# Gated memory attention block followed by product-key expert feed-forward, with layer norms

A Trainium2 kernel in raw Bass, and a series of changes to it. Each change is traced through the code, then its result is given.

Tiles of 128 tokens pass through a 15-stage software pipeline: every compute engine runs `pipeline(body)`, and `t[k]` is the tile that stands at stage `k` in a step. SyncE loads weights and hidden states, TensorE turns the weights and makes all products in PSUM, ScalarE evicts banks and evaluates exponentials and Silu, VectorE normalises, selects and weighs experts, and Pool forms key sums, reciprocal roots and candidate sums. The setup is numbered by the `SET_` constants: TensorE raises `s_set_ps` once a step is in its bank, and ScalarE raises `s_set_sb` once it has read that bank. Buffers such as `sums`, `picked`, `prob` and the PSUM banks are reused from tile to tile. Counting semaphores order these reuses, with some waits left out while `steady` is true.

## The inputs

The reference program's inputs, by name, type and shape:

~~~text
L0_attn_hidden_states: float32 [8, 2048, 256]
L0_attn_w_q: float32 [256, 256]
L0_attn_w_k: float32 [256, 256]
L0_attn_w_v: float32 [256, 256]
L0_attn_w_o: float32 [256, 256]
L0_attn_gate: float32 [1]
L0_attn_memory: float32 [256, 256]
L0_attn_memory_norm: float32 [256]
L0_ffn_W_up: float32 [1024, 256]
L0_ffn_W_down: float32 [256, 1024]
L0_ffn_W_q: float32 [512, 256]
L0_ffn_keys: float32 [4, 64, 2, 64]
L0_ffn_down_embed: float32 [1024, 256]
L0_ffn_up_embed: float32 [1024, 256]
~~~

## The kernel

This version passes the check below. Parts that the changes do not touch are left out, as marked.

~~~python
import concourse.bass as bass
from concourse import mybir
from contextlib import ExitStack
import math
def sandwich_kernel(nc, hidden, w_q, w_k, w_v, w_o, gate, memory, memory_norm,
                    W_up, W_down, W_rq, keys, down_embed, up_embed, out):
    fp32 = mybir.dt.float32
    ALU = mybir.AluOpType
    ACT = mybir.ActivationFunctionType
    AX = mybir.AxisListType
    BATCH, SEQ, D = hidden.shape
    P = 128
    DC = D // P
    DX = D + 2
    TILES = BATCH * SEQ // P
    CHUNKS = SEQ // P
    INNER = W_up.shape[0]
    IC = INNER // P
    HEADS, NKEYS, SIDES, KDIM = keys.shape
    GROUPS = SIDES * HEADS
    EXPERTS = down_embed.shape[0]
    EC = EXPERTS // P
    XIN = EXPERTS // NKEYS
    TOP = 8
    HALF = 512
    BLOCK = 32
    BLOCKS = P // BLOCK
    LAST_IN = EXPERTS - 1
    NEAR, WIDE = 2, 2
    FAR = TOP - NEAR
    NCAND = NEAR * TOP + FAR * WIDE
    LN_EPS = 1e-5
    EPS = 1e-6
    SLOTS = 8
    MID_SLOTS = 10
    EPS_COL = math.sqrt(D * LN_EPS)
    CONSTS = 14
    WARM = 9
    KEEP = 4
    PAIRS = GROUPS // 2
    FIRST_X = 6
    EARLY = 3
    LATE = TILES - 2
    TOPS = 3
    PAIRED = 12
    AHEAD = (10, 14)
    TURNED = 4
# ... lines 48 to 50 left out
    with ctx:
        def sb(name, shape, dt=fp32):
            return ctx.enter_context(nc.sbuf_tensor(name, shape, dt))
        def sem(name):
            return ctx.enter_context(nc.semaphore(name))
# ... lines 56 to 97 left out
        NC = HEADS * NCAND
# ... lines 99 to 105 left out
        w_way = nc.dram_tensor("w_way", [2, P, EXPERTS], fp32).ap()
        sk_blocks = sb("sk_blocks", [P, D])
        sk_way = nc.dram_tensor("sk_way", [2, P, D], fp32).ap()
        xn1_blocks = sb("xn1_blocks", [P, D])
        xn1_way = nc.dram_tensor("xn1_way", [2, D, P], fp32).ap()
        xn2_blocks = sb("xn2_blocks", [P, D])
        xn2_way = nc.dram_tensor("xn2_way", [2, D, P], fp32).ap()
# ... lines 113 to 121 left out
        wq_in, wk_in, wv_in, wo_in, mem_in, woT, memT = (
            sums[:, :, :, :].rearrange("p h x y -> p (h x y)")[:, n * DC * D:(n + 1) * DC * D].rearrange("p (c n) -> p c n", n=D)
            for n in range(7))
        wup_in = wexp[:, 0:2, :].rearrange("p h n -> p (h n)").rearrange("p (c n) -> p c n", n=D)
        wdown_in = (w_blocks[:, :], g_parts[:, :, :, :].rearrange("p i c t -> p (i c t)"))
        keys_in = (sums[0:NKEYS, :, :, :].rearrange("p h x y -> p (h x y)")[:, 7 * DC * D:7 * DC * D + GROUPS * KDIM]
                   .rearrange("p (s h n) -> p s h n", s=SIDES, n=KDIM))
        keysT = scores[:, :, :].rearrange("p (m g) n -> p m (g n)", g=2)
        warm = picked[:, 0, 0:2 * P]
        row_in = hT[0:1, 0, :, :].rearrange("p c n -> p (c n)")[:, 0:1 + D]
        de_in = prob[:, 0:2, :].rearrange("p h n -> p (h n)").rearrange("p (c n) -> p c n", n=D)
        wrq_in = prob[:, 2, :].rearrange("p (c n) -> p c n", n=D)
        banks = ctx.enter_context(nc.psum_tensor("banks", [P, 8, HALF], fp32))
        bank = [banks[:, n, :] for n in range(8)]
        turn_ps = bank[0][:, 0:D].rearrange("p (c n) -> p c n", n=P)
        qk_ps = bank[1]
        last_ps = [bank[n].rearrange("p (c n) -> p c n", n=P) for n in (0, 3)]
        mem_ps = bank[2][:, 0:DX]
        ds_ps = banks[:, 1:3, 0:DX]
        den_ps = banks[:, 2:4, D]
        def two_tiles(b):
            return b.rearrange("p (c t n) -> p c t n", t=2, n=P)
# ... lines 144 to 159 left out
        s_first_q = sem("first_pair_q_sigma")
        s_last_ps = sem("last_weights_turned")
        s_last_sums = sem("last_weights_summed")
        s_early_ps = sem("early_turned")
        s_early_sb = sem("early_evicted")
        s_const = sem("constants_ready")
        s_warm = sem("warm_up_filled")
        s_set_ps = sem("setup_in_psum")
        s_set_sb = sem("setup_evicted")
        s_gate = sem("gate_steps")
        s_gate_in = sem("gate_in")
        s_passed = sem("waits_passed")
        s_mem_x = sem("memory_norm_in")
# ... lines 173 to 268 left out
        LN_X, LN_O, LN_M, LN_Y = range(4)
        def wait(eng, s, value, most=None):
            value = value if most is None else min(value, most)
            if value > 0:
                eng.wait_ge(s, value)
        def moved(eng, sems, t, dmas, most=TILES, first=0):
            if first <= t < most:
                eng.wait_ge(sems[t % 2], 16 * dmas * len([u for u in range(first, t + 1) if u % 2 == t % 2]))
        def early(eng, kind, t):
            if (kind, t) in TURN:
                eng.wait_ge(s_early_sb, TURN[kind, t] + 1)
        def loaded(eng, t):
            if t < FIRST_X:
                eng.wait_ge(s_first_x[t], 16)
            else:
                eng.wait_ge(s_x_loaded, 16 * (t + 1 - FIRST_X))
        def alone(eng):
            eng.sem_inc(s_passed, 1)
        STAGES = 15
        KEPT = TILES - BATCH
        def pipeline(body):
            for step in range(TILES + STAGES - 1):
                body([t if 0 <= t < TILES else None for t in range(step, step - STAGES, -1)],
                     STAGES + SLOTS <= step < KEPT)
        def sig_k(t, c):
            return sig[:, 0, c, t % 2, :]
        def sig_q(t, c):
            return sig[:, q_buffer(t), c, t % 2, :]
        def q_buffer(t):
            return 1 if t < PAIRED else 1 + ((t - PAIRED) // 2 + 1) % 2
        def pair_of(t):
            return t // 2 * 2 % 4
        def ahead(t, stage):
            for lead in range(len(AHEAD) + 1):
                u = t[stage - lead]
                if u is not None and u not in AHEAD and len([a for a in AHEAD if a < u]) == lead:
                    return u
            return None
        def up_done(step):
            return step - 9
        def hidden_at(t):
            return t // 2 * 2 + 2 if paired_up(t) else t + 1
        def paired_up(t):
            return PAIRED <= t < LATE
        def y_bank(t):
            return bank[{TILES - 3: 5, TILES - 2: 1, TILES - 1: 2}.get(t, 4)][:, 0:D]
        def weights(t):
            return prob if t == TILES - 1 else wexp
        def seq_of(t):
            return t % BATCH
        def chunk_of(t):
            return t // BATCH
        def square_blocks(w):
            return [w[:, rc, dc * P:(dc + 1) * P] for dc in range(DC) for rc in range(DC)]
        def tall_blocks(w, dc, half):
            return [w[:, rc, dc * P:(dc + 1) * P] for rc in range(4 * half, 4 * half + 4)]
        def flat(wT):
            return wT.rearrange("p c n -> p (c n)")
        def head(x, h):
            return x[:, h, :, :].rearrange("p x y -> p (x y)")
        def per_head(x, width):
            return x.unsqueeze(2).broadcast_to([P, HEADS, width])
        parts = [(dc, half, slice(half * HALF, (half + 1) * HALF)) for dc in range(DC) for half in range(2)]
        SET_WQ, SET_WK, SET_GATE, SET_WO, SET_MEM_T, SET_WVO, SET_MEM, SET_KEYS = range(8)
        SET_UP = SET_KEYS + 1
        SET_ROUTE = SET_UP + len(parts)
        SET_DE = SET_ROUTE + DC
        SET_DOWN = SET_DE + len(parts)
        SET_ALL = SET_DOWN + IC // 2
        SET_BANK = (4, 5, 6, 7, 4, 5, 6, 7) + (4, 5, 6, 7) + (4, 5) + (6, 7, 4, 0) + (4, 0, 4, 0)
        SETUP = {SET_WQ: (s_wq_in, square_blocks(wq_in), flat(wqT[:, :, :])),
# ... lines 340 to 347 left out
        def setup_bank(n):
            return bank[SET_BANK[n]]
        turns = (("xn1", 0), ("xn1", 1), ("sk", 0), ("xn1", 2), ("sk", 1), ("xn2", 0), ("sk", 2), ("xn2", 1), ("xn2", 2),
                 ("xn2", LATE), ("xn2", LATE + 1))
        TURN = {turn: n for n, turn in enumerate(turns)}
        GATE_SUM, GATE_ALL = 1, 6
        CENT_PARTS = 4
        CENT_UE = 2 + CENT_PARTS
        block = ctx.enter_context(nc.Block())
        @block.sync
        def _(sp):
            def first_x(t):
                sp.dma_start(x_in[:, t % SLOTS, :], x_tiles[:, chunk_of(t), seq_of(t), :]).then_inc(s_first_x[t], 16)
            def weight(dst, src, s_in):
                sp.dma_start(dst[:, :, :], src.rearrange("(c p) n -> p c n", p=P)).then_inc(s_in, 16)
# ... lines 363 to 370 left out
            weight(mem_in, memory, s_mem_in)
            weight(wv_in, w_v, s_wv_in)
            first_x(3)
            for dc in range(DC):
                sp.dma_start(mem_x[:, dc, D:D + 1],
                             memory_norm[dc * P:(dc + 1) * P].rearrange("(p a) -> p a", a=1)).then_inc(s_mem_x, 16)
            sp.dma_start(keys_in[:, :, :, :], keys.rearrange("h k s n -> k s h n")).then_inc(s_keys_in, 16)
            weight(wup_in, W_up, s_wup_in)
            first_x(4)
            sp.dma_start(wrq_in[:, :, :], W_rq.rearrange("(m n) d -> n m d", n=P)).then_inc(s_wrq_in, 16)
            first_x(5)
            weight(de_in, down_embed, s_de_in)
            for dc in range(DC):
                sp.dma_start(wdown_in[dc], W_down[dc * P:(dc + 1) * P, :]).then_inc(s_wdown_in, 16)
            weight(ue, up_embed, s_ue_in)
            def gather(dst, way, s_in):
                for j in range(BLOCKS):
                    sp.dma_start(dst[j * BLOCK:(j + 1) * BLOCK, :, :],
                                 way.rearrange("(i q) (j n) -> j q i n", q=BLOCK, j=BLOCKS)[j]).then_inc(s_in, 16)
            def scatter(way, blocks, s_out):
                for i in range(BLOCKS):
                    sp.dma_start(way.rearrange("(k q) t -> q k t", q=BLOCK)[:, :, i * BLOCK:(i + 1) * BLOCK],
                                 blocks[i * BLOCK:(i + 1) * BLOCK, :].rearrange("q (k t) -> q k t", t=BLOCK)).then_inc(s_out, 16)
            def turned_in(dst, way, s_in):
                sp.dma_start(dst, way.rearrange("(c p) n -> p c n", p=P)).then_inc(s_in, 16)
            def xn1_out(x):
                wait(sp, s_xn1_blocks_turned, x + 1 - EARLY)
                moved(sp, s_xn1_blocks_in, x - 2, 1, TILES, EARLY)
                scatter(xn1_way[x % 2, :, :], xn1_blocks, s_xn1_blocks_out[x % 2])
            def xn1_in(x):
                moved(sp, s_xn1_blocks_out, x, BLOCKS, TILES, EARLY)
                wait(sp, s_v_in_psum, x + 1 - TURNED)
                turned_in(xn1T[:, :, x % TURNED, :], xn1_way[x % 2, :, :], s_xn1_blocks_in[x % 2])
# ... lines 404 to 452 left out
        def _(pool):
            nc.gpsimd.memset(ident[:, :], 0.0).then_inc(s_const, 1)
            nc.gpsimd.memset(causal[:, :], 1.0).then_inc(s_const, 1)
            nc.gpsimd.memset(minus_half[:, :], -0.5).then_inc(s_const, 1)
            nc.gpsimd.memset(ones_row[:, :], 1.0).then_inc(s_const, 1)
            nc.gpsimd.memset(v_one[:, :, D:DX], 1.0).then_inc(s_const, 1)
            nc.gpsimd.memset(mem_x[:, :, DX - 1:DX], 0.0).then_inc(s_const, 1)
            nc.gpsimd.memset(zero[:, :], 0.0).then_inc(s_const, 1)
            nc.gpsimd.memset(mix[:, D:], EPS_COL).then_inc(s_const, 1)
            nc.gpsimd.memset(y_sb[:, D:], EPS_COL).then_inc(s_const, 1)
            nc.gpsimd.memset(centring[:, :, :], -1.0 / D).then_inc(s_const, 1)
            nc.gpsimd.memset(scores[:, :, :], 0.0).then_inc(s_const, 1)
            pool.wait_ge(s_const, CONSTS - 3)
            nc.gpsimd.affine_select(out=ident[:, :], in_=ident[:, :], compare_op=ALU.not_equal, fill=1.0, base=0,
                                    pattern=[[-1, P]], channel_multiplier=1).then_inc(s_const, 1)
            nc.gpsimd.affine_select(out=causal[:, :], in_=causal[:, :], compare_op=ALU.is_ge, fill=0.0, base=0,
                                    pattern=[[1, P]], channel_multiplier=-1).then_inc(s_const, 1)
            nc.gpsimd.affine_select(out=centring[:, :, :], in_=centring[:, :, :], compare_op=ALU.not_equal, fill=1.0 - 1.0 / D,
                                    base=0, pattern=[[P, DC], [-1, D]], channel_multiplier=1).then_inc(s_const, 1)
            pool.wait_ge(s_const, CONSTS)
            def centre_ue(parts):
                n = EC // CENT_PARTS
                for part in parts:
                    if part == 0:
                        pool.wait_ge(s_ue_cent, 1)
                        nc.gpsimd.tensor_scalar(ue_sum[:, :], ue_sum[:, :], 1.0 / D, None, ALU.mult).then_inc(s_ue_cent, 1)
                        pool.wait_ge(s_ue_cent, 2)
                    w, rows = ue[:, part * n:(part + 1) * n, :], ue_sum[:, part * n:(part + 1) * n]
                    nc.gpsimd.tensor_tensor(w, w, rows.unsqueeze(2).broadcast_to([P, n, D]), ALU.subtract).then_inc(s_ue_cent, 1)
            def zero_states():
                for b in range(BATCH):
                    nc.gpsimd.memset(state[:, b, :, :], 0.0).then_inc(s_state_zero, 1)
            def power(n, m):
                return nc.gpsimd.tensor_tensor(rstd[:, n, m:m + 1], var_eps[:, n, m:m + 1], minus_half[:, :], ALU.pow)
            def pairs(x, y):
                for a0, na, nb, at0 in ((0, NEAR, TOP, 0), (NEAR, FAR, WIDE, NEAR * TOP)):
                    yield (slice(at0, at0 + na * nb), nb,
                           x[:, :, a0:a0 + na].unsqueeze(3).broadcast_to([P, HEADS, na, nb]),
                           y[:, :, 0:nb].unsqueeze(2).broadcast_to([P, HEADS, na, nb]))
            def candidates(kind, cols, nb):
                return (cand[:, :, kind * NCAND + cols.start:kind * NCAND + cols.stop]
                        .rearrange("p h (a b) -> p h a b", b=nb))
            def key_sums(k):
                return nc.gpsimd.tensor_tensor(sums[:, k, :, :],
                                               scores[:, k, 0:XIN].unsqueeze(2).broadcast_to([P, XIN, NKEYS]),
                                               scores[:, HEADS + k, :].unsqueeze(1).broadcast_to([P, XIN, NKEYS]),
                                               ALU.add)
            def body(t, steady):
# ... lines 501 to 505 left out
                if t[9] is not None:
                    pool.wait_ge(s_cand_exp_ready, t[9] + 1)
                    pool.wait_ge(s_cand_mask_ready, t[9] + 1)
                    nc.gpsimd.tensor_tensor(cprob[:, :, :], cmask[:, :, :], cdif[:, :, 0:NCAND], ALU.mult).then_inc(s_cand_prob_ready, 1)
                    key_sums(2).then_inc(s_head_2_sums_ready, 1)
                if t[10] is not None:
                    if t[10] < TILES - 1:
                        pool.wait_ge(s_head_pairs_summed, 16 * (t[10] + 1))
                        pool.dma_start(wexp[:, HEADS - 1, :], wexp[:, 1, :], accum_op=ALU.add).then_inc(s_heads_summed, 16)
                if t[13] is not None:
                    pool.wait_ge(s_y_var_eps, t[13] + 1)
                    power(LN_Y, t[13] % 2).then_inc(s_y_rstd, 1)
                if t[9] is not None:
                    pool.wait_ge(s_cand_prob_ready, t[9] + 1)
                    pool.wait_ge(s_softmax_inverses, t[9] + 1)
                    nc.gpsimd.tensor_tensor(z_last[:, :].rearrange("p (h n) -> p h n", h=HEADS), cprob[:, :, :],
                                            per_head(rz[:, t[9] % 2, :], NCAND), ALU.mult).then_inc(s_last_expert_in_ready, 1)
                if t[7] is not None:
                    pool.wait_ge(s_x_mid_var_eps, t[7] + 1)
                    power(LN_M, t[7] % 2).then_inc(s_x_mid_rstd, 1)
                if t[9] is not None:
                    if t[9] == 0:
                        centre_ue((0, 1))
                    if t[9] == 1:
                        centre_ue((2, 3))
                    pool.wait_ge(s_head_0_weights_ready, t[9] + 1)
                    pool.wait_ge(s_last_expert_weight, t[9] + 1)
                    nc.gpsimd.tensor_tensor(weights(t[9])[:, 0, LAST_IN:], weights(t[9])[:, 0, LAST_IN:], w_last[:, t[9] % 2:t[9] % 2 + 1], ALU.add).then_inc(s_last_expert_added, 1)
                if t[8] is not None:
                    pool.wait_ge(s_route_scores_ready, t[8] + 1)
                    key_sums(0).then_inc(s_head_0_sums_ready, 1)
                    pool.wait_ge(s_top_keys, t[8] + 1)
                    for kind in range(2):
                        for cols, nb, x, y in pairs(top[:, kind, :, :], top[:, 2, :, :]):
# ... lines 540 to 542 left out
                if x is not None:
                    pool.wait_ge(s_x_var_eps, x + 1)
                    power(LN_X, x % 2).then_inc(s_x_rstd, 1)
                    if x + 1 in AHEAD:
                        pool.wait_ge(s_x_var_eps, x + 2)
                        power(LN_X, (x + 1) % 2).then_inc(s_x_rstd, 1)
                    if x == 1:
                        zero_states()
                if t[9] is not None:
                    if t[9] < TILES - 1:
                        pool.wait_ge(s_last_expert_added, t[9] + 1)
                        pool.wait_ge(s_head_2_weights_ready, t[9] + 1)
                        pool.wait_ge(s_head_3_weights_ready, t[9] + 1)
                        pool.wait_ge(s_head_1_weights_ready, t[9] + 1)
                        pool.dma_start(wexp[:, 1::2, :], wexp[:, 0::2, :], accum_op=ALU.add).then_inc(s_head_pairs_summed, 16)
                if t[8] is not None:
                    pool.wait_ge(s_best_ready, t[8] + 1)
                    nc.gpsimd.tensor_tensor(cdif[:, :, :], cand_best[:, :, NCAND:], per_head(best[:, :, 0], NCAND + TOP),
                                            ALU.subtract).then_inc(s_differences_ready, 1)
                    nc.gpsimd.tensor_tensor(neg_max[:, t[8] % 2, :], zero[:, :], best[:, :, 0], ALU.subtract).then_inc(s_neg_max_ready, 1)
                    key_sums(1).then_inc(s_head_1_sums_ready, 1)
            pipeline(body)
        @block.tensor
        def _(pe):
            pe.wait_ge(s_warm, 1)
            for _ in range(WARM):
                nc.tensor.matmul(qk_ps[:, 0:P], warm[:, 0:P], warm[:, P:], start=True, stop=True)
            pe.wait_ge(s_const, CONSTS)
            def free_bank(n, turns=0):
                if n == SET_MEM:
                    pe.wait_ge(s_gate, GATE_SUM)
                wait(pe, s_early_sb, turns)
                for m in range(n - 1, -1, -1):
                    if SET_BANK[m] == SET_BANK[n]:
                        pe.wait_ge(s_set_sb, m + 1)
                        break
                return setup_bank(n)
            def turn_weight(n, turns=0, loads=1):
                s_in, blocks, _ = SETUP[n]
                b = free_bank(n, turns)
                pe.wait_ge(s_in, 16 * loads)
                for k, w in enumerate(blocks):
                    last = nc.tensor.transpose(b[:, k * P:(k + 1) * P], w, ident[:, :])
                last.then_inc(s_set_ps, 1)
# ... lines 587 to 593 left out
            def turn_wo():
                turn_centred(SET_WO, 1, [[wo_in[:, c, m * P:(m + 1) * P] for c in range(DC)] for m in range(DC)])
            def turn_wdown(pair, turns):
                turn_centred(SET_DOWN + pair, DC, [[wdown_in[c][:, i * P:(i + 1) * P] for c in range(DC)]
                                                   for i in (2 * pair, 2 * pair + 1)], turns)
# ... lines 599 to 603 left out
                                                start=(mc == 0), stop=(mc == DC - 1))
                last.then_inc(s_set_ps, 1)
            def turn_keys():
                b = free_bank(SET_KEYS)
                pe.wait_ge(s_keys_in, 16)
                for side in range(SIDES):
                    for h in range(0, HEADS, 2):
                        m = (side * HEADS + h) // 2
                        last = nc.tensor.transpose(b[:, m * NKEYS:(m + 1) * NKEYS], keys_in[:, side, h:h + 2, :].rearrange("p h n -> p (h n)"),
                                                   ident[0:NKEYS, 0:NKEYS])
                last.then_inc(s_set_ps, 1)
            def make_route():
                pe.wait_ge(s_wrq_in, 16)
                pe.wait_ge(s_set_sb, SET_KEYS + 1)
                for dc in range(DC):
                    b = free_bank(SET_ROUTE + dc)
                    for m in range(PAIRS):
                        last = nc.tensor.matmul(b[:, m * P:(m + 1) * P], wrq_in[:, m, dc * P:(dc + 1) * P],
                                                keysT[:, m, :], start=True, stop=True)
                    last.then_inc(s_set_ps, 1)
            def keep_warm(out):
                for _ in range(KEEP):
                    nc.tensor.matmul(out[:, 0:D], ident[:, :], wqT[:, 0, :], start=True, stop=True)
            def turn(kind, t, block):
                n = TURN[kind, t]
                wait(pe, s_early_sb, n)
                for c in range(DC):
                    last = nc.tensor.transpose(turn_ps[:, c, :], block(c), ident[:, :])
                last.then_inc(s_early_ps, 1)
            def turn_xn(kind, xn, s_ready, t):
                pe.wait_ge(s_ready, t + 1)
                turn(kind, t, lambda c: xn[:, c * P:(c + 1) * P])
# ... lines 636 to 638 left out
            nc.tensor.matmul(free_bank(SET_GATE)[:, 0:1 + D], ones_row[:, :], row_in[:, :],
                             start=True, stop=True).then_inc(s_set_ps, 1)
            def product(out, chunks, lhs, rhs, start=True, stop=True):
                for c in range(chunks):
                    last = nc.tensor.matmul(out, lhs(c), rhs(c), start=(start and c == 0), stop=(stop and c == chunks - 1))
                return last
# ... lines 645 to 651 left out
            def add_turned(h, s_ready, value):
                pe.wait_ge(s_ready, value)
                for c in range(EC):
                    last = nc.tensor.matmul(last_ps[c // 4][:, c % 4, :], prob[:, h, c * P:(c + 1) * P], ident[:, :],
                                            start=(h == 0 and c % 4 == 0), stop=(h > 0 and c % 4 == 3))
                last.then_inc(s_last_ps, 1)
            def y_hidden(t):
                pe.wait_ge(s_hidden_1_ready, hidden_at(t))
                pe.wait_ge(s_hidden_0_ready, hidden_at(t))
                y_free(t)
                product(y_bank(t), IC, lambda c: hT[:, t % 4, c, :], lambda c: wdownT[:, c, :], stop=False).then_inc(s_y_hidden_in_psum, 1)
# ... lines 663 to 675 left out
            def two_tile_q_or_k(dst, w, t):
                for ec in range(DC):
                    last = product(two_tiles(dst)[:, ec, :, :], DC, lambda c: w[:, c, ec * P:(ec + 1) * P],
                                   lambda c: xn1T[:, c, t % TURNED:t % TURNED + 2, :])
                return last
            def body(t, steady):
# ... lines 682 to 769 left out
                if t[9] is not None:
                    if t[9] == 0:
                        pe.wait_ge(s_set_sb, SET_DOWN)
                    if not steady:
                        wait(pe, s_head_2_selected, t[9])
                    product(d_ps[0], DC, lambda c: xn2T[:, c, t[9] % TURNED, :], lambda c: deT[:, c, 0:HALF]).then_inc(s_down_0_in_psum, 1)
                if t[7] is not None:
                    pe.wait_ge(s_v_ready, t[7] + 1)
                    if t[7] >= BATCH:
                        product(num_ps, DC, lambda c: sig_q(t[7], c), lambda c: state[:, seq_of(t[7]), c, :], stop=False)
                    if t[7] == 0:
                        pe.wait_ge(s_set_sb, SET_MEM_T + 1)
                        times_wo(SET_MEM, memT)
                        turn_keys()
                        pe.wait_ge(s_mem_x, 16 * DC)
                        pe.wait_ge(s_set_sb, SET_MEM + 1)
                    wait(pe, s_hidden_0_ready, up_done(t[7] + 7), TILES)
                    product(mem_ps, DC, lambda c: sig_q(t[7], c), lambda c: mem_x[:, c, :]).then_inc(s_mem_in_psum, 1)
                    if t[7] == 3:
                        turn_wdown(1, TURN['xn2', 1] + 1)
                    if t[7] == 4:
                        turn_wdown(2, 0)
                        turn_wdown(3, TURN['xn2', 2] + 1)
                    if t[7] == 4:
                        keep_warm(d_ps[1])
                    if t[12] == 0:
                        pe.wait_ge(s_set_sb, SET_ALL)
                        y_hidden(0)
                    pe.wait_ge(s_v_ready, t[7] + 1)
                    pe.wait_ge(s_scores_masked, t[7] + 1)
                    nc.tensor.matmul(num_ps, at[:, :], v_one[:, t[7] % 2, :], start=t[7] < BATCH, stop=True).then_inc(s_num_in_psum, 1)
                    if t[7] == 0:
                        turn('sk', 0, lambda c: sig_k(0, c))
                    if t[7] == 1:
                        turn('sk', 1, lambda c: sig_k(1, c))
                    if t[7] == 2:
                        pe.wait_ge(s_set_sb, SET_DOWN)
                        turn('sk', 2, lambda c: sig_k(2, c))
                if t[9] is not None:
                    product(d_ps[1], DC, lambda c: xn2T[:, c, t[9] % TURNED, :], lambda c: deT[:, c, HALF:]).then_inc(s_down_1_in_psum, 1)
                if t[8] is not None:
                    early(pe, 'sk', t[8])
                    moved(pe, s_sk_blocks_in, t[8], BLOCKS, KEPT, EARLY)
                    wait(pe, s_mix_memory_part, t[8] + 2, TILES)
                    if not steady:
                        wait(pe, s_hidden_0_ready, up_done(t[8] + 8), TILES)
                    if t[8] < KEPT:
                        for c in range(DC):
                            last = nc.tensor.matmul(ds_ps[:, c, :], sk_nat[:, t[8] % 2, :, c], v_one[:, t[8] % 2, :], start=True, stop=True)
                        last.then_inc(s_state_add_in_psum, 1)
                    if t[8] == 3:
                        pe.wait_ge(s_set_sb, SET_ALL)
                        keep_warm(bank[0])
                if t[12] is not None:
                    if 0 < t[12] < TILES - 1:
                        pe.wait_ge(s_hidden_1_ready, hidden_at(t[12]))
                        pe.wait_ge(s_hidden_0_ready, hidden_at(t[12]))
                        if not steady:
                            y_free(t[12])
                        product(y_bank(t[12]), IC, lambda c: hT[:, t[12] % 4, c, :], lambda c: wdownT[:, c, :], stop=False).then_inc(s_y_hidden_in_psum, 1)
                    if t[12] == TILES - 2:
# ... lines 831 to 835 left out
        def _(act):
            def evict(first, last):
                for n in range(first, last):
                    act.wait_ge(s_set_ps, n + 1)
                    nc.scalar.copy(SETUP[n][2], setup_bank(n)).then_inc(s_set_sb, 1)
            def evict_wvo():
                act.wait_ge(s_gate, GATE_ALL)
                act.wait_ge(s_set_ps, SET_WVO + 1)
                nc.scalar.activation(flat(wvo[:, :, :]), setup_bank(SET_WVO), ACT.Copy, scale=gates[:, 1:2]).then_inc(s_set_sb, 1)
            def evict_mem():
                act.wait_ge(s_set_ps, SET_MEM + 1)
                nc.scalar.activation(mem_x[:, :, 0:D], setup_bank(SET_MEM).rearrange("p (c n) -> p c n", n=D), ACT.Copy,
                                     scale=gates[:, 0:1]).then_inc(s_set_sb, 1)
            def evict_keys():
                act.wait_ge(s_const, CONSTS)
                act.wait_ge(s_set_ps, SET_KEYS + 1)
                turned = setup_bank(SET_KEYS)[:, 0:PAIRS * NKEYS].rearrange("p (m n) -> p m n", n=NKEYS)
                nc.scalar.copy(keysT[0:KDIM, :, 0:NKEYS], turned[0:KDIM, :, :])
                nc.scalar.copy(keysT[KDIM:, :, NKEYS:], turned[KDIM:, :, :]).then_inc(s_set_sb, 1)
            def evict_route():
                for dc in range(DC):
                    act.wait_ge(s_set_ps, SET_ROUTE + dc + 1)
                    nc.scalar.copy(route[:, dc, :], setup_bank(SET_ROUTE + dc)).then_inc(s_set_sb, 1)
            def turned(kind, t, dst):
                n = TURN[kind, t]
                act.wait_ge(s_early_ps, n + 1)
                nc.scalar.copy(dst[:, t % 2, :, :].rearrange("p n c -> p c n") if kind == 'sk' else dst[:, :, t % TURNED, :], turn_ps).then_inc(s_early_sb, 1)
            evict(SET_WQ, SET_WK + 1)
            act.wait_ge(s_set_ps, SET_GATE + 1)
            nc.scalar.activation(gtmp[:, 0:1], setup_bank(SET_GATE)[:, 0:1], ACT.Exp, scale=-1.0).then_inc(s_set_sb, 1)
            def hidden(t, half):
                s_up, s_ready = ((s_up_0_in_psum, s_hidden_0_ready), (s_up_1_in_psum, s_hidden_1_ready))[half]
# ... lines 868 to 875 left out
            def pair_of_free(t):
                return t // 2 * 2 - 2
            def body(t, steady):
# ... lines 879 to 982 left out
                if t[9] is not None:
                    if t[9] == 0:
                        act.wait_ge(s_route_scores_in_psum, 2)
                        nc.scalar.copy(flat(scores), sc_ps[:, :]).then_inc(s_route_scores_ready, 1)
                    if t[9] == 1:
                        act.wait_ge(s_route_scores_in_psum, 3)
                        nc.scalar.copy(flat(scores), sc_ps[:, :]).then_inc(s_route_scores_ready, 1)
                    if t[9] == 2:
                        act.wait_ge(s_route_scores_in_psum, 4)
                        nc.scalar.copy(flat(scores), sc_ps[:, :]).then_inc(s_route_scores_ready, 1)
                    if t[9] < TILES - 1:
                        wait(act, s_head_pairs_summed, 16 * t[9])
                    act.wait_ge(s_head_0_weighed, t[9] + 1)
                    nc.scalar.activation(weights(t[9])[:, 0, :], prob[:, 0, :], ACT.Silu).then_inc(s_head_0_weights_ready, 1)
                    if t[9] == TILES - 1:
                        act.wait_ge(s_head_1_weighed, TILES)
                        nc.scalar.activation(prob[:, 1, :], prob[:, 1, :], ACT.Silu).then_inc(s_head_1_weights_ready, 1)
                    act.wait_ge(s_last_expert_in_ready, t[9] + 1)
                    act.wait_ge(s_last_down_ready, t[9] + 1)
                    nc.scalar.activation(z_last[:, :], z_last[:, :], ACT.Silu, scale=last_down[:, t[9] % 2:t[9] % 2 + 1],
                                         accum_out=w_last[:, t[9] % 2:t[9] % 2 + 1]).then_inc(s_last_expert_weight, 1)
                    act.wait_ge(s_head_2_weighed, t[9] + 1)
                    nc.scalar.activation(weights(t[9])[:, 2, :], prob[:, 2, :], ACT.Silu).then_inc(s_head_2_weights_ready, 1)
                if t[12] is not None:
                    act.wait_ge(s_y_in_psum, t[12] + 1)
                    wait(act, s_x_out_ready, t[12])
                    nc.scalar.copy(y_sb[:, 0:D], y_bank(t[12])).then_inc(s_y_ready, 1)
                if t[8] is not None:
                    if t[8] not in range(1, 4):
                        act.wait_ge(s_route_scores_in_psum, t[8] + 1)
                        nc.scalar.copy(flat(scores), sc_ps[:, :]).then_inc(s_route_scores_ready, 1)
                    if t[8] == 0:
                        evict(SET_DE, SET_DE + len(parts))
            pipeline(body)
        @block.vector
        def _(dve):
            nc.vector.memset(warm, 1.0).then_inc(s_warm, 1)
            def gates_from_sums():
                dve.wait_ge(s_set_sb, SET_GATE + 1)
                nc.vector.reduce_sum(gtmp[:, 2:3], setup_bank(SET_GATE)[:, 1:1 + D], axis=AX.X).then_inc(s_gate, 1)
                nc.vector.tensor_scalar(gtmp[:, 1:2], gtmp[:, 0:1], 1.0, None, ALU.add).then_inc(s_gate, 1)
                dve.wait_ge(s_gate, 2)
                nc.vector.reciprocal(gtmp[:, 0:1], gtmp[:, 1:2]).then_inc(s_gate, 1)
                nc.vector.tensor_scalar(gtmp[:, 3:4], gtmp[:, 2:3], EPS, None, ALU.is_ge).then_inc(s_gate, 1)
                dve.wait_ge(s_gate, 4)
                nc.vector.tensor_tensor(gates[:, 0:1], gtmp[:, 0:1], gtmp[:, 3:4], ALU.mult).then_inc(s_gate, 1)
                nc.vector.tensor_scalar(gates[:, 1:2], gtmp[:, 0:1], -1.0, 1.0, ALU.mult, ALU.add).then_inc(s_gate, 1)
            def blocks(x):
                return x.rearrange("p (c j q) -> p j c q", j=BLOCKS, q=BLOCK)
            def turned_blocks(x, chunks):
                return x[:, :].rearrange("p (j t c) -> p j c t", j=BLOCKS, c=chunks)
            def turned_chunks(x):
                return x[:, :].rearrange("p (c j t) -> p j c t", j=BLOCKS, c=DC)
            def sigma(dst, exp, relu):
                return nc.vector.scalar_tensor_tensor(dst, two_tiles(exp), 1.0, two_tiles(relu), ALU.min, ALU.add)
            def normed(dst, src, n, m):
                return nc.vector.tensor_scalar(dst, src, mv[:, n, m, 0:1], rstd[:, n, m:m + 1], ALU.subtract, ALU.mult)
            def x_stats(x):
                loaded(dve, x)
                nc.vector.bn_stats(stats[:, LN_X, x % 2, :], x_in[:, x % SLOTS, :]).then_inc(s_x_stats, 1)
            def x_moments(x):
                dve.wait_ge(s_x_stats, x + 1)
                nc.vector.bn_aggr(mv[:, LN_X, x % 2, :], stats[:, LN_X, x % 2, :]).then_inc(s_x_moments, 1)
            def x_eps(x):
                dve.wait_ge(s_x_moments, x + 1)
                nc.vector.tensor_scalar(var_eps[:, LN_X, x % 2:x % 2 + 1], mv[:, LN_X, x % 2, 1:2], LN_EPS, None, ALU.add).then_inc(s_x_var_eps, 1)
            def xn1_made(x):
                normed(xn1[:, :], x_in[:, x % SLOTS, :], LN_X, x % 2).then_inc(s_xn1_ready, 1)
            def xn1_turned(x):
                dve.wait_ge(s_xn1_ready, x + 1)
                moved(dve, s_xn1_blocks_out, x - 1, BLOCKS, TILES, EARLY)
                nc.vector.transpose(turned_chunks(xn1_blocks), blocks(xn1[:, :])).then_inc(s_xn1_blocks_turned, 1)
            def body(t, steady):
# ... lines 1056 to 1058 left out
                if t[10] is not None:
# ... lines 1060 to 1062 left out
                    nc.vector.scalar_tensor_tensor(picked[:, 1, :], head(sums, 3), best[:, 3, TOP - 1:TOP], down,
                                                   ALU.is_ge, ALU.mult).then_inc(s_head_3_selected, 1)
                if t[8] is not None:
                    dve.wait_ge(s_x_mid_stats, t[8] + 1)
                    nc.vector.bn_aggr(mv[:, LN_M, t[8] % 2, :], stats[:, LN_M, t[8] % 2, :]).then_inc(s_x_mid_moments, 1)
                    dve.wait_ge(s_x_mid_moments, t[8] + 1)
                    nc.vector.tensor_scalar(var_eps[:, LN_M, t[8] % 2:t[8] % 2 + 1], mv[:, LN_M, t[8] % 2, 1:2], LN_EPS, None, ALU.add).then_inc(s_x_mid_var_eps, 1)
                if t[10] is not None:
                    dve.wait_ge(s_head_2_sums_ready, t[10] + 1)
                    nc.vector.scalar_tensor_tensor(picked[:, 0, :], head(sums, 2), best[:, 2, TOP - 1:TOP], down,
                                                   ALU.is_ge, ALU.mult).then_inc(s_head_2_selected, 1)
                if t[7] is not None:
                    if t[7] == PAIRED:
                        dve.wait_ge(s_first_q_exp, 1)
                        sigma(sig[:, q_buffer(PAIRED), :, :, :], first_q_ps, first_q).then_inc(s_first_q, 1)
                    if t[7] < TILES - 1:
                        dve.wait_ge(s_exp_qk_ready, t[7] + 1)
                        if t[7] < PAIRED:
                            nc.vector.scalar_tensor_tensor(sig[:, 0:2, :, t[7] % 2, :].rearrange("p s c n -> p (s c) n"),
                                                           qk_ps.rearrange("p (c n) -> p c n", n=P), 1.0, rqk[:, :, :],
                                                           ALU.min, ALU.add).then_inc(s_sigma_ready, 1)
                        else:
                            dst = sig[:, 0, :, :, :] if t[7] % 2 == 0 else sig[:, q_buffer(t[7] + 1), :, :, :]
                            sigma(dst, qk_ps, flat(rqk)).then_inc(s_sigma_ready, 1)
                if t[10] is not None:
                    dve.wait_ge(s_head_2_prob_ready, t[10] + 1)
                    dve.wait_ge(s_head_2_selected, t[10] + 1)
                    nc.vector.scalar_tensor_tensor(prob[:, 2, :], picked[:, 0, :], rz[:, t[10] % 2, 2:3], prob[:, 2, :],
                                                   ALU.mult, ALU.mult).then_inc(s_head_2_weighed, 1)
                if t[8] is not None:
                    if t[8] == 1:
# ... lines 1094 to 1200 left out
                if t[9] is not None:
# ... lines 1202 to 1212 left out
                    nc.vector.scalar_tensor_tensor(prob[:, 1, :], picked[:, 1, :], rz[:, t[9] % 2, 1:2], prob[:, 1, :],
                                                   ALU.mult, ALU.mult).then_inc(s_head_1_weighed, 1)
                for lead, a in enumerate(AHEAD):
                    if t[3 - lead] == a:
# ... lines 1217 to 1226 left out
                if t[7] is not None:
                    dve.wait_ge(s_mix_rstd, t[7] + 1)
                    nc.vector.scalar_tensor_tensor(x_mid[:, t[7] % MID_SLOTS, :], mix[:, 0:D], rstd[:, LN_O, t[7] % 2:t[7] % 2 + 1],
                                                   x_in[:, t[7] % SLOTS, :], ALU.mult, ALU.add).then_inc(s_x_mid_ready, 1)
                    if t[7] == 1:
                        dve.wait_ge(s_ue_in, 16)
                        nc.vector.reduce_sum(ue_sum[:, :], ue[:, :, :], axis=AX.X).then_inc(s_ue_cent, 1)
                if t[9] is not None:
                    dve.wait_ge(s_head_0_selected, t[9] + 1)
                    dve.wait_ge(s_head_0_prob_ready, t[9] + 1)
                    nc.vector.scalar_tensor_tensor(prob[:, 0, :], picked[:, 0, :], rz[:, t[9] % 2, 0:1], prob[:, 0, :],
                                                   ALU.mult, ALU.mult).then_inc(s_head_0_weighed, 1)
                    nc.vector.tensor_tensor(cmask[:, :, :], cand_out, per_head(best[:, :, TOP - 1], NCAND), ALU.is_ge).then_inc(s_cand_mask_ready, 1)
                x = ahead(t, 4)
                if x is not None and x + 1 not in AHEAD:
                    if 1 <= x <= EARLY:
                        dve.wait_ge(s_early_ps, TURN['xn1', x - 1] + 1)
                    dve.wait_ge(s_x_rstd, x + 1)
# ... lines 1245 to 1255 left out
_INS = ["L0_attn_hidden_states", "L0_attn_w_q", "L0_attn_w_k", "L0_attn_w_v", "L0_attn_w_o", "L0_attn_gate",
        "L0_attn_memory", "L0_attn_memory_norm", "L0_ffn_W_up", "L0_ffn_W_down", "L0_ffn_W_q", "L0_ffn_keys",
        "L0_ffn_down_embed", "L0_ffn_up_embed"]
def kernel(**inputs):
# ... lines 1260 to 1264 left out
    for name in _INS:
        a = _np.ascontiguousarray(inputs[name])
        arrays[f"in_{name}_dram"] = a
        args.append(nc.dram_tensor(f"in_{name}_dram", a.shape, mybir.dt.from_np(a.dtype), kind="ExternalInput").ap())
    shape = inputs["L0_attn_hidden_states"].shape
    args.append(nc.dram_tensor("out_0_dram", shape, mybir.dt.float32, kind="ExternalOutput").ap())
# ... lines 1271 to 1274 left out
~~~

## The check

Each version is built for the chip and then run in the instruction-level simulator with its race detector on. The run must end, and the outputs must be finite and agree with the reference within bounds. A version can fail by a data race (a PSUM bank conflict among them), a semaphore race, a deadlock, NaN or inf, wrong values, a read of memory that it has not written, or a refusal by the build. The simulator fills memory that was never written with NaN and refuses most reads of bytes that still belong to an earlier tile.

## Change 1, to the kernel above

~~~diff
--- before.py
+++ after.py
@@ -36,7 +36,6 @@
     EPS_COL = math.sqrt(D * LN_EPS)
     CONSTS = 14
     WARM = 9
-    KEEP = 4
     PAIRS = GROUPS // 2
     FIRST_X = 6
     EARLY = 3
@@ -564,9 +563,6 @@
             pipeline(body)
         @block.tensor
         def _(pe):
-            pe.wait_ge(s_warm, 1)
-            for _ in range(WARM):
-                nc.tensor.matmul(qk_ps[:, 0:P], warm[:, 0:P], warm[:, P:], start=True, stop=True)
             pe.wait_ge(s_const, CONSTS)
             def free_bank(n, turns=0):
                 if n == SET_MEM:
@@ -621,9 +617,6 @@
                         last = nc.tensor.matmul(b[:, m * P:(m + 1) * P], wrq_in[:, m, dc * P:(dc + 1) * P],
                                                 keysT[:, m, :], start=True, stop=True)
                     last.then_inc(s_set_ps, 1)
-            def keep_warm(out):
-                for _ in range(KEEP):
-                    nc.tensor.matmul(out[:, 0:D], ident[:, :], wqT[:, 0, :], start=True, stop=True)
             def turn(kind, t, block):
                 n = TURN[kind, t]
                 wait(pe, s_early_sb, n)
@@ -790,11 +783,6 @@
                     if t[7] == 4:
                         turn_wdown(2, 0)
                         turn_wdown(3, TURN['xn2', 2] + 1)
-                    if t[7] == 4:
-                        keep_warm(d_ps[1])
-                    if t[12] == 0:
-                        pe.wait_ge(s_set_sb, SET_ALL)
-                        y_hidden(0)
                     pe.wait_ge(s_v_ready, t[7] + 1)
                     pe.wait_ge(s_scores_masked, t[7] + 1)
                     nc.tensor.matmul(num_ps, at[:, :], v_one[:, t[7] % 2, :], start=t[7] < BATCH, stop=True).then_inc(s_num_in_psum, 1)
@@ -817,11 +805,10 @@
                         for c in range(DC):
                             last = nc.tensor.matmul(ds_ps[:, c, :], sk_nat[:, t[8] % 2, :, c], v_one[:, t[8] % 2, :], start=True, stop=True)
                         last.then_inc(s_state_add_in_psum, 1)
-                    if t[8] == 3:
+                if t[12] is not None:
+                    if t[12] == 0:
                         pe.wait_ge(s_set_sb, SET_ALL)
-                        keep_warm(bank[0])
-                if t[12] is not None:
-                    if 0 < t[12] < TILES - 1:
+                    if t[12] < TILES - 1:
                         pe.wait_ge(s_hidden_1_ready, hidden_at(t[12]))
                         pe.wait_ge(s_hidden_0_ready, hidden_at(t[12]))
                         if not steady:
~~~

The change drops the opening warm-up matmuls and both `keep_warm` calls, removes the `s_set_sb` wait at `t[8] == 3`, and moves tile 0's `y_hidden` product into the general `t[12]` block. Two things are to be checked: whether every product that reuses a setup bank or reads `wdownT` still follows the needed `s_set_sb` count, and whether writes to `picked` stay ordered after the `warm` memset.

`SET_BANK` lists 22 setup steps on banks 4, 5, 6, 7 and 0. The last four, from `SET_DOWN` = 18, use only banks 4 and 0, so banks 6 and 7 stay covered by `pe.wait_ge(s_set_sb, SET_DOWN)` at `t[9] == 0`, and bank 5 by the earlier `pe.wait_ge(s_set_sb, SET_DE)`. In bank 0 the entries of `turns` left after `turn_wdown(3, ...)` are those for `LATE` and `LATE + 1`. Bank 4 is `y_bank(0)`: its product, with its read of `wdownT`, stands in step 12 behind `pe.wait_ge(s_set_sb, SET_ALL)`. `t[12] < TILES - 1` admits tile 0, so one `start=True` product opens the bank, and `y_free` runs because `steady` begins at step 23. Every printed reuse keeps its count.

`warm` is part of `picked`, filled by VectorE's first instruction, and no TensorE read remains. The printed uses of `picked` are VectorE's own, in `t[9]` and `t[10]` blocks, from step 9. In step 8 VectorE waits for `s_x_mid_moments`, raised by its own later `bn_aggr`. The Trainium skill's PSUM page calls the VectorE queue strict FIFO, so that count proves the memset finished.

Verdict: it passes the check.

Result: the version passed the check.

## Change 2, on top of change 1

This one passes the check and is taken as given; a later change starts from it.

~~~diff
--- before.py
+++ after.py
@@ -34,9 +34,7 @@
     SLOTS = 8
     MID_SLOTS = 10
     EPS_COL = math.sqrt(D * LN_EPS)
-    CONSTS = 14
-    WARM = 9
-    PAIRS = GROUPS // 2
+    CONSTS = 13
     FIRST_X = 6
     EARLY = 3
     LATE = TILES - 2
@@ -124,12 +122,11 @@
         wup_in = wexp[:, 0:2, :].rearrange("p h n -> p (h n)").rearrange("p (c n) -> p c n", n=D)
         wdown_in = (w_blocks[:, :], g_parts[:, :, :, :].rearrange("p i c t -> p (i c t)"))
         keys_in = (sums[0:NKEYS, :, :, :].rearrange("p h x y -> p (h x y)")[:, 7 * DC * D:7 * DC * D + GROUPS * KDIM]
-                   .rearrange("p (s h n) -> p s h n", s=SIDES, n=KDIM))
-        keysT = scores[:, :, :].rearrange("p (m g) n -> p m (g n)", g=2)
-        warm = picked[:, 0, 0:2 * P]
+                   .rearrange("p (h s n) -> p h s n", s=SIDES, n=KDIM))
+        keysT = scores[0:KDIM, :, :]
         row_in = hT[0:1, 0, :, :].rearrange("p c n -> p (c n)")[:, 0:1 + D]
         de_in = prob[:, 0:2, :].rearrange("p h n -> p (h n)").rearrange("p (c n) -> p c n", n=D)
-        wrq_in = prob[:, 2, :].rearrange("p (c n) -> p c n", n=D)
+        wrq_in = prob[0:KDIM, 2:4, :].rearrange("p h n -> p (h n)").rearrange("p (c n) -> p c n", n=D)
         banks = ctx.enter_context(nc.psum_tensor("banks", [P, 8, HALF], fp32))
         bank = [banks[:, n, :] for n in range(8)]
         turn_ps = bank[0][:, 0:D].rearrange("p (c n) -> p c n", n=P)
@@ -162,7 +159,6 @@
         s_early_ps = sem("early_turned")
         s_early_sb = sem("early_evicted")
         s_const = sem("constants_ready")
-        s_warm = sem("warm_up_filled")
         s_set_ps = sem("setup_in_psum")
         s_set_sb = sem("setup_evicted")
         s_gate = sem("gate_steps")
@@ -373,10 +369,10 @@
             for dc in range(DC):
                 sp.dma_start(mem_x[:, dc, D:D + 1],
                              memory_norm[dc * P:(dc + 1) * P].rearrange("(p a) -> p a", a=1)).then_inc(s_mem_x, 16)
-            sp.dma_start(keys_in[:, :, :, :], keys.rearrange("h k s n -> k s h n")).then_inc(s_keys_in, 16)
+            sp.dma_start(keys_in[:, :, :, :], keys.rearrange("h k s n -> k h s n")).then_inc(s_keys_in, 16)
             weight(wup_in, W_up, s_wup_in)
             first_x(4)
-            sp.dma_start(wrq_in[:, :, :], W_rq.rearrange("(m n) d -> n m d", n=P)).then_inc(s_wrq_in, 16)
+            sp.dma_start(wrq_in[:, :, :], W_rq.rearrange("(g n) d -> n g d", n=KDIM)).then_inc(s_wrq_in, 16)
             first_x(5)
             weight(de_in, down_embed, s_de_in)
             for dc in range(DC):
@@ -603,9 +599,9 @@
                 b = free_bank(SET_KEYS)
                 pe.wait_ge(s_keys_in, 16)
                 for side in range(SIDES):
-                    for h in range(0, HEADS, 2):
-                        m = (side * HEADS + h) // 2
-                        last = nc.tensor.transpose(b[:, m * NKEYS:(m + 1) * NKEYS], keys_in[:, side, h:h + 2, :].rearrange("p h n -> p (h n)"),
+                    for h in range(HEADS):
+                        g = side * HEADS + h
+                        last = nc.tensor.transpose(b[0:KDIM, g * NKEYS:(g + 1) * NKEYS], keys_in[:, h, side, :],
                                                    ident[0:NKEYS, 0:NKEYS])
                 last.then_inc(s_set_ps, 1)
             def make_route():
@@ -613,9 +609,9 @@
                 pe.wait_ge(s_set_sb, SET_KEYS + 1)
                 for dc in range(DC):
                     b = free_bank(SET_ROUTE + dc)
-                    for m in range(PAIRS):
-                        last = nc.tensor.matmul(b[:, m * P:(m + 1) * P], wrq_in[:, m, dc * P:(dc + 1) * P],
-                                                keysT[:, m, :], start=True, stop=True)
+                    for g in range(GROUPS):
+                        last = nc.tensor.matmul(b[:, g * NKEYS:(g + 1) * NKEYS], wrq_in[:, g, dc * P:(dc + 1) * P],
+                                                keysT[:, g, :], start=True, stop=True)
                     last.then_inc(s_set_ps, 1)
             def turn(kind, t, block):
                 n = TURN[kind, t]
@@ -834,11 +830,8 @@
                 nc.scalar.activation(mem_x[:, :, 0:D], setup_bank(SET_MEM).rearrange("p (c n) -> p c n", n=D), ACT.Copy,
                                      scale=gates[:, 0:1]).then_inc(s_set_sb, 1)
             def evict_keys():
-                act.wait_ge(s_const, CONSTS)
                 act.wait_ge(s_set_ps, SET_KEYS + 1)
-                turned = setup_bank(SET_KEYS)[:, 0:PAIRS * NKEYS].rearrange("p (m n) -> p m n", n=NKEYS)
-                nc.scalar.copy(keysT[0:KDIM, :, 0:NKEYS], turned[0:KDIM, :, :])
-                nc.scalar.copy(keysT[KDIM:, :, NKEYS:], turned[KDIM:, :, :]).then_inc(s_set_sb, 1)
+                nc.scalar.copy(keysT[:, :, :], setup_bank(SET_KEYS)[0:KDIM, :].rearrange("p (g n) -> p g n", n=NKEYS)).then_inc(s_set_sb, 1)
             def evict_route():
                 for dc in range(DC):
                     act.wait_ge(s_set_ps, SET_ROUTE + dc + 1)
@@ -1003,7 +996,6 @@
             pipeline(body)
         @block.vector
         def _(dve):
-            nc.vector.memset(warm, 1.0).then_inc(s_warm, 1)
             def gates_from_sums():
                 dve.wait_ge(s_set_sb, SET_GATE + 1)
                 nc.vector.reduce_sum(gtmp[:, 2:3], setup_bank(SET_GATE)[:, 1:1 + D], axis=AX.X).then_inc(s_gate, 1)
~~~

## Change 3, to the kernel above

~~~diff
--- before.py
+++ after.py
@@ -564,9 +564,6 @@
             pipeline(body)
         @block.tensor
         def _(pe):
-            pe.wait_ge(s_warm, 1)
-            for _ in range(WARM):
-                nc.tensor.matmul(qk_ps[:, 0:P], warm[:, 0:P], warm[:, P:], start=True, stop=True)
             pe.wait_ge(s_const, CONSTS)
             def free_bank(n, turns=0):
                 if n == SET_MEM:
~~~

The change removes the TensorE wait on `s_warm` and the `WARM` matmuls into `qk_ps`, keeping the VectorE memset of `warm` and both `keep_warm` calls. Two things are to be checked: whether later accesses to `picked` are ordered after the `warm` memset without that wait, and whether the first real use of each `qk_ps` region depends on nothing the removed matmuls left there.

`warm` is `picked[:, 0, 0:2 * P]`, and its memset is VectorE's first instruction. The printed uses of `picked` are VectorE's own, in `t[9]` and `t[10]` blocks, so from step 9. In step 8 VectorE passes `dve.wait_ge(s_x_mid_moments, t[8] + 1)`, a count raised by its own `bn_aggr`, issued after the memset. The Trainium skill's PSUM page calls the VectorE queue strict FIFO, so the memset is complete by then. `s_warm` merely stays at 1, and TensorE no longer reads `warm` at all.

`qk_ps` is bank 1, 512 columns. The removed matmuls wrote columns 0 to 127 only, each with `start=True, stop=True`, and raised no semaphore, so they left no open group and no wait counted them. VectorE's read for `t[7] < PAIRED` takes all four 128-column chunks in one instruction, behind `s_exp_qk_ready`; three of them never held warm-up data. The first chunk held 128.0, a sum of 128 ones, so adding to it would already have spoilt the kernel above. `product` starts with `start=True` at `c == 0`. Nothing depends on the dropped data.

Verdict: it passes the check.

Result: the version passed the check.

## Change 4, on top of change 2

~~~diff
--- before.py
+++ after.py
@@ -456,7 +456,6 @@
             nc.gpsimd.memset(mix[:, D:], EPS_COL).then_inc(s_const, 1)
             nc.gpsimd.memset(y_sb[:, D:], EPS_COL).then_inc(s_const, 1)
             nc.gpsimd.memset(centring[:, :, :], -1.0 / D).then_inc(s_const, 1)
-            nc.gpsimd.memset(scores[:, :, :], 0.0).then_inc(s_const, 1)
             pool.wait_ge(s_const, CONSTS - 3)
             nc.gpsimd.affine_select(out=ident[:, :], in_=ident[:, :], compare_op=ALU.not_equal, fill=1.0, base=0,
                                     pattern=[[-1, P]], channel_multiplier=1).then_inc(s_const, 1)
@@ -1047,7 +1046,12 @@
                     dve.wait_ge(s_x_mid_moments, t[8] + 1)
                     nc.vector.tensor_scalar(var_eps[:, LN_M, t[8] % 2:t[8] % 2 + 1], mv[:, LN_M, t[8] % 2, 1:2], LN_EPS, None, ALU.add).then_inc(s_x_mid_var_eps, 1)
                 if t[10] is not None:
+                    dve.wait_ge(s_head_0_selected, t[10] + 1)
+                    dve.wait_ge(s_head_0_prob_ready, t[10] + 1)
+                    nc.vector.scalar_tensor_tensor(prob[:, 0, :], picked[:, 0, :], rz[:, t[10] % 2, 0:1], prob[:, 0, :],
+                                                   ALU.mult, ALU.mult).then_inc(s_head_0_weighed, 1)
                     dve.wait_ge(s_head_2_sums_ready, t[10] + 1)
+                    dve.wait_ge(s_head_0_weighed, t[10] + 1)
                     nc.vector.scalar_tensor_tensor(picked[:, 0, :], head(sums, 2), best[:, 2, TOP - 1:TOP], down,
                                                    ALU.is_ge, ALU.mult).then_inc(s_head_2_selected, 1)
                 if t[7] is not None:
@@ -1211,10 +1215,6 @@
                         dve.wait_ge(s_ue_in, 16)
                         nc.vector.reduce_sum(ue_sum[:, :], ue[:, :, :], axis=AX.X).then_inc(s_ue_cent, 1)
                 if t[9] is not None:
-                    dve.wait_ge(s_head_0_selected, t[9] + 1)
-                    dve.wait_ge(s_head_0_prob_ready, t[9] + 1)
-                    nc.vector.scalar_tensor_tensor(prob[:, 0, :], picked[:, 0, :], rz[:, t[9] % 2, 0:1], prob[:, 0, :],
-                                                   ALU.mult, ALU.mult).then_inc(s_head_0_weighed, 1)
                     nc.vector.tensor_tensor(cmask[:, :, :], cand_out, per_head(best[:, :, TOP - 1], NCAND), ALU.is_ge).then_inc(s_cand_mask_ready, 1)
                 x = ahead(t, 4)
                 if x is not None and x + 1 not in AHEAD:
~~~

The change removes the Pool memset of `scores` and defers head 0's weighing on VectorE to the next step's `t[10]` block. Two things are to be checked: whether every element of `scores` is written before it is read, and whether VectorE can reach the deferred `s_head_0_weighed` increment without results that Pool issues only after its wait on `s_head_0_weights_ready`.

In the version it starts from, `keysT` is `scores[0:KDIM, :, :]`. `evict_keys` writes all of it in one copy, and `make_route` reads it after `pe.wait_ge(s_set_sb, SET_KEYS + 1)`, with no block that must be zero. Pool's `key_sums` reads behind `s_route_scores_ready`, raised by a copy into all of `flat(scores)`. Ten memsets and three `affine_select` calls now give exactly `CONSTS` = 13. No element is read unwritten.

In step s Pool waits for tile s - 9, whose weighing VectorE issues in step s + 1. After the last-expert addition Pool meets `pool.wait_ge(s_route_scores_ready, t[8] + 1)`. From step 12, ScalarE makes that copy after `act.wait_ge(s_head_2_weighed, t[9] + 1)`, which VectorE also raises in step s + 1, behind the new weighing. Pool's later work there already trailed that block, so VectorE cannot have needed it sooner. In steps 9 to 11 the copy comes earlier, but VectorE passes the same lines at the same stage offsets. `s_last_expert_added` is awaited beside `s_head_2_weights_ready`. Head 2's selection overwrites `picked[:, 0, :]` after an unconditional wait for `s_head_0_weighed`.

Verdict: it passes the check.

Result: the version passed the check.

## Change 5, on top of change 1

~~~diff
--- before.py
+++ after.py
@@ -373,10 +373,10 @@
             for dc in range(DC):
                 sp.dma_start(mem_x[:, dc, D:D + 1],
                              memory_norm[dc * P:(dc + 1) * P].rearrange("(p a) -> p a", a=1)).then_inc(s_mem_x, 16)
-            sp.dma_start(keys_in[:, :, :, :], keys.rearrange("h k s n -> k s h n")).then_inc(s_keys_in, 16)
+            sp.dma_start(keys_in[:, :, :, :], keys.rearrange("h k s n -> k h s n")).then_inc(s_keys_in, 16)
             weight(wup_in, W_up, s_wup_in)
             first_x(4)
-            sp.dma_start(wrq_in[:, :, :], W_rq.rearrange("(m n) d -> n m d", n=P)).then_inc(s_wrq_in, 16)
+            sp.dma_start(wrq_in[:, :, :], W_rq.rearrange("(g n) d -> n g d", n=KDIM)).then_inc(s_wrq_in, 16)
             first_x(5)
             weight(de_in, down_embed, s_de_in)
             for dc in range(DC):
@@ -563,6 +563,9 @@
             pipeline(body)
         @block.tensor
         def _(pe):
+            pe.wait_ge(s_warm, 1)
+            for _ in range(WARM):
+                nc.tensor.matmul(qk_ps[:, 0:P], warm[:, 0:P], warm[:, P:], start=True, stop=True)
             pe.wait_ge(s_const, CONSTS)
             def free_bank(n, turns=0):
                 if n == SET_MEM:
~~~

The change loads `keys` head-major and `W_rq` in groups of `KDIM` rows, and restores the `s_warm` wait with the warm-up matmuls into `qk_ps`. Two things are to be checked: whether the warm-up's accesses to `picked` and `qk_ps` are ordered against their later users, and whether both DMA sources match the shapes and index order of `keys_in` and `wrq_in` that `turn_keys` and `make_route` use.

TensorE reads `warm` after `pe.wait_ge(s_warm, 1)`. VectorE's printed write of `picked[:, 0, :]` waits for `s_head_2_sums_ready`; Pool raises it a step after its wait for `s_route_scores_ready`, raised by ScalarE, whose preamble waited for the `SET_GATE` matmul issued after the nine warm-ups. The Trainium skill's TensorE page has matmuls complete in program order. The warm-ups close their group in `qk_ps` with `stop=True`. This place holds.

`keys_in` is viewed as `"p (s h n) -> p s h n"`, and `turn_keys` takes `keys_in[:, side, h:h + 2, :]`. The source now runs head first: walked in order, source row 1 is head 0, side 1, and it lands at side 0, head 1. `wrq_in` has 128 partitions with four rows of `D`; the source has `KDIM` = 64 with eight. Source row g = 4 of n = 0, `W_rq` row 256, lands on partition 1, m = 0, where `make_route` expects row 1.

The element counts agree, so both loads complete and all data is finite. The routing matrix mixes rows and keys of different groups, other experts are picked, and the output has wrong values.

Verdict: it gives wrong values.

Result: the version gave wrong values.

~~~text
output 0 (8, 2048, 256): relative error 3.125e-02 (under 2e-2 is asked for); farthest at (7, 1377, 150): 0.49290457367897034 for -0.4312441647052765
~~~
